# A change to a kernel

A Trainium2 kernel in raw Bass. Each change is traced through the code before it is run; then its result is given, and at the end why.

## The inputs

From the reference program:

~~~python
kernel_name = 'mk_flamingo_gated_d4_seqx_r4_8f46d0'
~~~

The reference program's inputs, by name, type and shape:

~~~text
x: float32 [4, 512, 256]
ctx_1024: float32 [4, 64, 256]
mask_Bx1xSxS2_if1: int32 [4, 1, 512, 64]
mask_Bx1xS2_if1: int32 [4, 1, 64]
g_xattn: float32 [4]
g_ffn: float32 [4]
L0_xattn_Wq: float32 [256, 256]
L0_xattn_Wk: float32 [256, 256]
L0_xattn_Wv: float32 [256, 256]
L0_xattn_Wo: float32 [256, 256]
L0_xattn_bo: float32 [256]
L0_ffn_gate_w: float32 [8, 256]
L0_ffn_we_gate: float32 [8, 256, 256]
L0_ffn_we_up: float32 [8, 256, 256]
L0_ffn_we_down: float32 [8, 256, 256]
L0_ffn_ws_gate: float32 [512, 256]
L0_ffn_ws_up: float32 [512, 256]
L0_ffn_ws_down: float32 [256, 512]
L1_xattn_in_proj_w: float32 [768, 256]
L1_xattn_in_proj_b: float32 [768]
L1_xattn_out_w: float32 [256, 256]
L1_xattn_out_b: float32 [256]
L1_ffn_w1: float32 [8, 704, 256]
L1_ffn_w2: float32 [8, 256, 704]
L1_ffn_w3: float32 [8, 704, 256]
L1_ffn_new_w1: float32 [1, 704, 256]
L1_ffn_new_w2: float32 [1, 256, 704]
L1_ffn_new_w3: float32 [1, 704, 256]
L1_ffn_gate_weight: float32 [8, 256]
L1_ffn_new_gate_weight: float32 [1, 256]
L1_ffn_gate_bias: float32 [1]
L2_xattn_Wq_c: float32 [256, 256]
L2_xattn_bq_c: float32 [256]
L2_xattn_Wk_s: float32 [256, 256]
L2_xattn_bk_s: float32 [256]
L2_xattn_Wv_s: float32 [256, 256]
L2_xattn_bv_s: float32 [256]
L2_xattn_Wq_s: float32 [256, 256]
L2_xattn_bq_s: float32 [256]
L2_xattn_Wk_c: float32 [256, 256]
L2_xattn_bk_c: float32 [256]
L2_xattn_Wv_c: float32 [256, 256]
L2_xattn_bv_c: float32 [256]
L2_xattn_Wg: float32 [256, 512]
L2_xattn_bg: float32 [256]
L2_ffn_norm_weight: float32 [256]
L2_ffn_router_weight: float32 [8, 256]
L2_ffn_gate_up_weight: float32 [8, 1408, 256]
L2_ffn_down_weight: float32 [8, 256, 704]
L2_ffn_residual_alpha: float32 []
L3_xattn_Wq: float32 [256, 256]
L3_xattn_bq: float32 [256]
L3_xattn_Wk: float32 [256, 256]
L3_xattn_bk: float32 [256]
L3_xattn_Wv: float32 [256, 256]
L3_xattn_bv: float32 [256]
L3_xattn_Wo: float32 [256, 256]
L3_xattn_bo: float32 [256]
L3_ffn_w_gate: int32 [768, 256]
L3_ffn_w_up: int32 [768, 256]
L3_ffn_w_down: int32 [256, 768]
~~~

## The kernel

This version passes the check below. Parts that the changes do not touch are left out, as marked.

~~~python
from contextlib import ExitStack
import concourse.bass as bass
from concourse import mybir
P = 128
F32 = mybir.dt.float32
F32R = mybir.dt.float32r
BF16 = mybir.dt.bfloat16
I32 = mybir.dt.int32
ALU = mybir.AluOpType
ACT = mybir.ActivationFunctionType
AX = mybir.AxisListType
B, S, D, SK = 4, 512, 256, 64
NT = B * S // P
TB = S // P
KC = D // P
LN_EPS = 1e-5
C_ID, C_TRI, C_ONE = 0, 128, 256
C_HB16 = 384
C_HB32 = 392
C_REV = 396
C_J = 405
C_WB = 445
C_CNT = 453
C_WBIAS = 501
C_INT = 549
NC = C_INT + 512
class Chain:
    def __init__(self, eng, sem):
        self.eng, self.sem, self.n = eng, sem, 0
    def add(self, ins):
        self.n += 1
        ins.then_inc(self.sem, 1)
    def wait(self):
        self.eng.wait_ge(self.sem, self.n)
    def link(self, ins):
        self.add(ins)
        self.wait()
class Core:
    def __init__(self, nc, ctx, ins, out):
        self.nc, self.ins, self.out, self.sems = nc, ins, out, []
        sb = lambda n, s, d=F32: ctx.enter_context(nc.sbuf_tensor(n, s, d))
# ... lines 42 to 53 left out
        self.ps = ctx.enter_context(nc.psum_tensor("ps", [P, 8, 512], F32))
        self.ident = self.cst[:, C_ID:C_ID + P]
        self.xs_dram = nc.dram_tensor("sorted_rows", (44 * P, D), F32).ap()
        self.y_dram = nc.dram_tensor("expert_rows", (44 * P, D), F32).ap()
        self.stored = nc.alloc_semaphore(name="output_stored")
        self.x_landed = [nc.alloc_semaphore(name=f"x_landed{b}") for b in range(B)]
    def load_x(self, eng, b):
        eng.dma_start(self.X[:, b * TB:(b + 1) * TB, :],
                      self.ins["x"][b * S:(b + 1) * S].rearrange("(t p) d -> p t d", p=P)).then_inc(self.x_landed[b], 16)
    def sem(self, name):
        self.sems.append(self.nc.alloc_semaphore(name=name))
        return self.sems[-1]
    def clear(self):
        self.nc.clear_and_free_semaphores(self.sems)
        self.nc.all_engine_barrier()
        self.sems = []
class Combine:
    DEPTH = 2 * TB
    def __init__(self, k, sb, sem):
        self.k, self.rows_valid = k, k.pending
        k.pending = 0
        self.rows = sb("gathered_rows", [P, self.DEPTH, 2, D])
        self.gathered = [sem(f"gathered{i}") for i in range(self.DEPTH)]
        self.first, self.added = sem("first_added"), sem("both_added")
    def pool_gather(self, pool, t):
        nc, k, i = self.k.nc, self.k, t % self.DEPTH
        if t >= self.DEPTH:
            pool.wait_ge(self.added, t - self.DEPTH + 1)
        for s in range(2):
            nc.gpsimd.indirect_dma_start(
                out=self.rows[:, i, s], out_offset=None, in_=k.y_dram[0:self.rows_valid],
                in_offset=bass.IndirectOffsetOnAxis(ap=k.slot[:, s, t:t + 1], axis=0)).then_inc(self.gathered[i], 16)
    def dve_add(self, dve, tiles):
        nc, k = self.k.nc, self.k
        for t in tiles:
            dve.wait_ge(self.gathered[t % self.DEPTH], 32 * (t // self.DEPTH + 1))
            nc.vector.scalar_tensor_tensor(k.X[:, t, :], self.rows[:, t % self.DEPTH, 0], k.wt[:, 0, t:t + 1],
                                           k.X[:, t, :], ALU.mult, ALU.add).then_inc(self.first, 1)
        for t in tiles:
            dve.wait_ge(self.first, t + 1)
            nc.vector.scalar_tensor_tensor(k.X[:, t, :], self.rows[:, t % self.DEPTH, 1], k.wt[:, 1, t:t + 1],
                                           k.X[:, t, :], ALU.mult, ALU.add).then_inc(self.added, 1)
class Norm:
# ... lines 97 to 105 left out
        self.step = sem(name + "_norm_step")
        self.xt_ready = sem(name + "_xt_ready")
# ... lines 108 to 115 left out
    def rsqrt(self, dve, v, y, t, hv, ti):
        nc, ch = self.k.nc, self.chain
        ch.add(nc.vector.tensor_scalar(hv, v, -0.5, None, ALU.mult))
        ch.link(nc.vector.tensor_scalar(ti, v.bitcast(I32), 1, None, ALU.logical_shift_right))
        ch.link(nc.vector.tensor_scalar(y.bitcast(I32), ti, -1.0, float(0x5F3759DF), ALU.mult, ALU.add))
        for _ in range(3):
            ch.link(nc.vector.tensor_tensor(t, y, y, ALU.mult))
            ch.link(nc.vector.tensor_tensor(t, t, hv, ALU.mult))
            ch.link(nc.vector.scalar_tensor_tensor(y, t, 1.5, y, ALU.add, ALU.mult))
    def pool_gather(self, pool, b):
        if self.combine:
            for t in range(b * TB, (b + 1) * TB):
                self.combine.pool_gather(pool, t)
# ... lines 129 to 141 left out
    def dve_rstd(self, dve, b, nb=1):
        nc, ch = self.k.nc, self.chain
        ch.wait()
        for t in range(b * TB, (b + nb) * TB):
            ch.add(nc.vector.bn_aggr(self.mv[:, t, :], self.st[:, t, :]))
        ch.wait()
        v = self.v[:, :, b * TB:(b + nb) * TB]
        ch.link(nc.vector.tensor_scalar(v[:, 0, :], self.mv[:, b * TB:(b + nb) * TB, 1], LN_EPS, None, ALU.add))
        self.rsqrt(dve, v[:, 0, :], v[:, 1, :], v[:, 2, :], v[:, 3, :], v[:, 4, :].bitcast(I32))
        dve.sem_inc(self.rstd_done, nb)
    def normalise(self, eng, t):
        k = self.k
        eng.tensor_scalar(k.XN[:, t, :], k.X[:, t, :], self.mv[:, t, 0:1], self.v[:, 1, t:t + 1],
                          ALU.subtract, ALU.mult).then_inc(self.normed, 1)
    def dve_norm(self, dve, b, nb=1):
        tiles = range(b * TB, (b + nb) * TB)
        self.dve_stats(dve, tiles)
        self.dve_rstd(dve, b, nb)
        for t in tiles:
            self.normalise(self.k.nc.vector, t)
    def pool_normalise(self, pool, b):
        pool.wait_ge(self.rstd_done, b + 1)
        for t in range(b * TB, (b + 1) * TB):
            self.normalise(self.k.nc.gpsimd, t)
    def pe_transpose(self, pe, b, bank):
        nc, k = self.k.nc, self.k
        if not self.reuse:
            pe.wait_ge(self.normed, TB * (b + 1))
        for c in range(KC):
            for i in range(TB):
                last = nc.tensor.transpose(k.ps[:, bank + c, i * P:(i + 1) * P],
                                           k.XN[:, b * TB + i, c * P:(c + 1) * P], k.ident)
        last.then_inc(self.xt_ready, 1)
    def act_evacuate(self, act, b, bank):
        nc, k = self.k.nc, self.k
        act.wait_ge(self.xt_ready, b + 1)
        dst = (self.xh if self.split else self.xf)[:, b % 2]
        nc.scalar.activation(dst, k.ps[:, bank:bank + KC, :], ACT.Copy).then_inc(self.xh_done, 1)
    def dve_low(self, dve, b, bank):
        nc, k = self.k.nc, self.k
        dve.wait_ge(self.xh_done, b + 1)
        nc.vector.tensor_tensor(self.xl[:, b % 2], k.ps[:, bank:bank + KC, :],
                                self.xh[:, b % 2].bitcast(F32), ALU.subtract).then_inc(self.xl_done, 1)
def matmul3(nc, out, lh, ll, rh, rl, start, stop):
    nc.tensor.matmul(out, ll, rh, start=start, stop=False)
    nc.tensor.matmul(out, lh, rl, start=False, stop=False)
    return nc.tensor.matmul(out, lh, rh, start=False, stop=stop)
# ... lines 189 to 194 left out
        def _(sp):
            sp.dma_start(k.cst[:], k.ins["cst"]).then_inc(loaded, 16)
            sp.dma_start(k.ctxT[:], k.ins["ctxT"]).then_inc(loaded, 16)
            k.load_x(sp, 0)
            sp.wait_ge(loaded, 32)
        @block.gpsimd
        def _(pool):
            pool.dma_start(k.graw[:, 0:4], k.ins["g_xattn"].unsqueeze(0).to_broadcast([P, 4])).then_inc(gates_loaded, 16)
            pool.dma_start(k.graw[:, 4:8], k.ins["g_ffn"].unsqueeze(0).to_broadcast([P, 4])).then_inc(gates_loaded, 16)
        @block.scalar
        def _(act):
            act.wait_ge(gates_loaded, 32)
            nc.scalar.activation(k.tg[:], k.graw[:], ACT.Tanh)
        @block.vector
        def _(dve):
            dve.wait_ge(loaded, 32)
            nc.vector.tensor_copy(k.idb[:], k.ident)
            nc.vector.tensor_copy(k.trib[:], k.cst[:, C_TRI:C_TRI + P])
            nc.vector.tensor_copy(k.oneb[:], k.cst[:, C_ONE:C_ONE + P])
def attention16(k, layer):
    nc, ps = k.nc, k.ps
# ... lines 216 to 218 left out
    with ExitStack() as ctx:
        sb = lambda n, s, d=F32: ctx.enter_context(nc.sbuf_tensor(f"{tag}_{n}", s, d))
        sem = lambda n: k.sem(f"{tag}_{n}")
        norm = Norm(k, sb, sem, "n", True, loading=not biased)
        W = sb("w", [P, 4, KC, D])
# ... lines 224 to 233 left out
        E = sb("e", [P, 2, 16, SK])
# ... lines 235 to 260 left out
        oth_done, otl_done, y_ready, y_done = sem("oth_done"), sem("otl_done"), sem("y_ready"), sem("y_done")
        bias_scaled, bias_added = sem("bias_scaled"), sem("bias_added")
        BT, BS, BP, BO = 0, 2, 4, 6
# ... lines 264 to 317 left out
            def queries(b):
                act.wait_ge(q_ready, b + 1)
                for c in range(KC):
                    if biased:
                        nc.scalar.activation(qT[:, b % 2, c], ps[:, BT + c, :], ACT.Identity,
                                             bias=bqk[:, 0, c:c + 1]).then_inc(q_done, 1)
                    else:
                        nc.scalar.activation(qT[:, b % 2, c], ps[:, BT + c, :], ACT.Copy).then_inc(q_done, 1)
# ... lines 326 to 347 left out
        def _(dve):
# ... lines 349 to 388 left out
            for i in range(NT + 2):
# ... lines 390 to 405 left out
                if 2 <= i:
                    u = i - 2
                    dve.wait_ge(y_ready, u + 1)
                    dve.wait_ge(bias_added, u + 1)
                    nc.vector.scalar_tensor_tensor(k.X[:, u, :], ps[:, BO + u % 2, D:2 * D], gate, k.X[:, u, :],
# ... lines 411 to 424 left out
        def _(pe):
# ... lines 426 to 443 left out
            def queries(b):
                pe.wait_ge(norm.xl_done, b + 1)
                if b == 0:
                    pe.wait_ge(wl_done, 1)
                for c in range(KC):
                    for j in range(KC):
                        last = matmul3(nc, ps[:, BT + c, :], wqh[:, j, c * P:(c + 1) * P], wql[:, j, c * P:(c + 1) * P],
                                       norm.xh[:, b % 2, j], norm.xl[:, b % 2, j], j == 0, j == KC - 1)
                last.then_inc(q_ready, 1)
            def scores(t):
                b = t // TB
                pe.wait_ge(q_done, KC * (b + 1))
                if t == 0:
                    pe.wait_ge(kbd_done, 2)
                    pe.wait_ge(dstep, 4 if not biased else 6)
                else:
                    pe.wait_ge(sub_done, t)
# ... lines 461 to 472 left out
            for i in range(NT + 2):
# ... lines 474 to 494 left out
                if 2 <= i:
# ... lines 496 to 499 left out
                    for j in range(KC):
                        last = matmul3(nc, ps[:, BO + u % 2, D:2 * D], oth[:, u % 2, j], otl[:, u % 2, j],
                                       woh[:, j], wol[:, j], j == 0, j == KC - 1)
                    last.then_inc(y_ready, 1)
                if 1 <= i <= NT:
                    u = i - 1
# ... lines 506 to 519 left out
def window_attention(k):
    nc, ps = k.nc, k.ps
    H, HD, WK = 8, 32, 12
    HW = H * WK
    gate = k.tg[:, 1:2]
    with ExitStack() as ctx:
        sb = lambda n, s, d=F32: ctx.enter_context(nc.sbuf_tensor(f"a1_{n}", s, d))
        sem = lambda n: k.sem(f"a1_{n}")
        norm = Norm(k, sb, sem, "n", True)
        W = sb("w", [P, 4, KC, D])
# ... lines 530 to 536 left out
        E = sb("e", [P, 2, TB * H, WK])
# ... lines 538 to 550 left out
        oth_done, otl_done, y_ready, y_done = sem("oth_done"), sem("otl_done"), sem("y_ready"), sem("y_done")
        bias_scaled, bias_added = sem("bias_scaled"), sem("bias_added")
        BT, BS, BP, BY, BO = 0, 2, 3, 4, 6
        block = ctx.enter_context(nc.Block())
        @block.sync
        def _(sp):
            sp.dma_start(W[:], k.ins["w_a1"]).then_inc(loaded, 16)
            sp.dma_start(brow[:], k.ins["bo_a1"].unsqueeze(0).to_broadcast([P, D])).then_inc(loaded, 16)
            sp.dma_start(bqk[:], k.ins["bqk_a1"]).then_inc(loaded, 16)
            sp.dma_start(bv[:], k.ins["bv_a1"].unsqueeze(0)).then_inc(loaded, 16)
            sp.wait_ge(loaded, 64)
        @block.gpsimd
        def _(pool):
            norm.pool_gather(pool, 0)
            norm.pool_gather(pool, 1)
            pool.wait_ge(loaded, 64)
            nc.gpsimd.tensor_scalar(brow[:], brow[:], gate, 0.0, ALU.mult, ALU.add).then_inc(bias_scaled, 1)
            pool.wait_ge(bias_scaled, 1)
            for b in range(B):
                for t in range(b * TB, (b + 1) * TB):
                    pool.wait_ge(norm.normed, t + 1)
                    nc.gpsimd.tensor_tensor(k.X[:, t, :], k.X[:, t, :], brow[:], ALU.add).then_inc(bias_added, 1)
                if b + 2 < B:
                    norm.pool_gather(pool, b + 2)
# ... lines 575 to 583 left out
            def queries(b):
                norm.act_evacuate(act, b, BT)
                act.wait_ge(q_ready, b + 1)
                for c in range(KC):
                    nc.scalar.activation(qT[:, b % 2, c], ps[:, BT + c, :], ACT.Identity,
                                         bias=bqk[:, 0, c:c + 1]).then_inc(q_done, 1)
# ... lines 590 to 600 left out
        def _(dve):
# ... lines 602 to 629 left out
            for b in range(B):
# ... lines 631 to 650 left out
                nc.vector.tensor_tensor(otl[:, b % 2], ps[:, BO:BO + KC, :], oth[:, b % 2].bitcast(F32),
                                        ALU.subtract).then_inc(otl_done, 1)
                dve.wait_ge(y_ready, b + 1)
                dve.wait_ge(bias_added, TB * (b + 1))
                xb = k.X[:, b * TB:(b + 1) * TB, :]
                nc.vector.scalar_tensor_tensor(xb, ps[:, BY:BY + 2, :].rearrange("p a (t d) -> p (a t) d", t=2), gate, xb,
                                               ALU.mult, ALU.add).then_inc(y_done, 1)
        @block.tensor
        def _(pe):
            pe.wait_ge(loaded, 64)
            pe.wait_ge(ctxw_done, 1)
            for c in range(KC):
                for j in range(KC):
                    last = nc.tensor.matmul(ps[:, BY + c, 0:B * WK].rearrange("p (b s) -> p b s", b=B),
                                            W[:, 1, j, c * P:(c + 1) * P], ctxw[:, j, :, 0, :],
                                            start=(j == 0), stop=(j == KC - 1))
            last.then_inc(k_ready, 1)
            norm.pe_transpose(pe, 0, BT)
            for b in range(B):
# ... lines 670 to 672 left out
                for j in range(KC):
                    nc.tensor.matmul(out, ctxw[:, j, b].rearrange("p h s -> p (h s)"), W[:, 2, j, :],
                                     start=(j == 0), stop=False)
                nc.tensor.matmul(out, k.cst[0:1, C_ONE:C_ONE + HW], bv[:], start=False, stop=True).then_inc(v_ready, 1)
            for i in range(B + 1):
                if i < B:
# ... lines 679 to 683 left out
                    for c in range(KC):
                        for j in range(KC):
                            last = matmul3(nc, ps[:, BT + c, :], wqh[:, j, c * P:(c + 1) * P],
                                           wql[:, j, c * P:(c + 1) * P], norm.xh[:, i % 2, j], norm.xl[:, i % 2, j],
                                           j == 0, j == KC - 1)
                    last.then_inc(q_ready, 1)
# ... lines 690 to 694 left out
                    for t in range(TB):
                        for c in range(KC):
                            at = t * HW + c * HW // 2
                            last = nc.tensor.matmul(ps[:, BS, at:at + HW // 2], qT[:, i % 2, c, t * P:(t + 1) * P],
                                                    kbd[:, c, i].rearrange("p h s -> p (h s)"), start=True, stop=True)
                    last.then_inc(s_ready, 1)
                if i >= 1:
# ... lines 702 to 715 left out
                    for c in range(KC):
                        last = nc.tensor.matmul(ps[:, BO + c, :],
                                                vbd[:, b].rearrange("p h d -> p (h d)")[:, c * P:(c + 1) * P],
                                                pT[:, b % 2], start=True, stop=True)
                    last.then_inc(ot_ready, 1)
                    pe.wait_ge(otl_done, b + 1)
# ... lines 722 to 726 left out
                    for t in range(TB):
                        for j in range(KC):
                            last = matmul3(nc, ps[:, BY + t // 2, (t % 2) * D:(t % 2 + 1) * D],
                                           oth[:, b % 2, j, t * P:(t + 1) * P], otl[:, b % 2, j, t * P:(t + 1) * P],
                                           woh[:, j], wol[:, j], j == 0, j == KC - 1)
                    last.then_inc(y_ready, 1)
def experts_ffn(k, layer):
    with ExitStack() as ctx:
        hid = 256 if layer == 0 else 704
        m = Experts(k, ctx, layer, 9 if layer == 1 else 8, hid)
        route(k, m)
        if layer == 0:
            dense_ffn(k, 0, m)
        run_experts(k, m)
    k.pending = m.tiles * P
class Experts:
    def __init__(self, k, ctx, layer, n, hid):
        nc = k.nc
        self.layer, self.n, self.hid = layer, n, hid
        self.tag = f"f{layer}"
        self.tiles = (B * S * 2 - n) // P + n
        self.halves = 2 if hid > 512 else 1
        self.hcols = hid // self.halves
        self.chunks = -(-hid // P)
        self.wcols = KC * 2 * hid + self.chunks * D
        sb = lambda n, s, d=F32: ctx.enter_context(nc.sbuf_tensor(f"{self.tag}_{n}", s, d))
        sem = lambda n: k.sem(f"{self.tag}_{n}")
# ... lines 754 to 757 left out
        self.raw = sb("raw", [P, 2, self.wcols])
        self.wh = sb("wh", [P, 2, self.wcols], F32R)
        self.wl = sb("wl", [P, 2, self.wcols], F32R)
        self.raw_landed = [sem("raw_landed0"), sem("raw_landed1")]
        self.slot_done, self.scattered = sem("slot_done"), sem("scattered")
        self.w_hi, self.w_ready = sem("weights_hi"), sem("weights_ready")
    def pool_scatter(self, k, pool):
        for s in range(2):
            pool.wait_ge(self.slot_done, s + 1)
            for t in range(NT):
                k.nc.gpsimd.indirect_dma_start(
                    out=k.xs_dram, out_offset=bass.IndirectOffsetOnAxis(ap=k.slot[:, s, t:t + 1], axis=0),
                    in_=k.XN[:, t, :], in_offset=None).then_inc(self.scattered, 16)
    def pool_load(self, k, e):
        k.nc.gpsimd.dma_start(self.raw[:, e % 2], k.ins[f"we_{self.tag}"][e]).then_inc(self.raw_landed[e % 2], 16)
    def pool_split(self, k, pool, e):
        nc, raw, b = k.nc, self.raw, e % 2
        pool.wait_ge(self.raw_landed[b], 16 * (e // 2 + 1))
        nc.gpsimd.tensor_scalar(self.wh[:, b], raw[:, b], 1.0, 0.0, ALU.mult, ALU.add).then_inc(self.w_hi, 1)
        pool.wait_ge(self.w_hi, e + 1)
        nc.gpsimd.tensor_tensor(self.wl[:, b], raw[:, b], self.wh[:, b].bitcast(F32),
                                ALU.subtract).then_inc(self.w_ready, 1)
def route(k, m):
    nc, ps, n, layer = k.nc, k.ps, m.n, m.layer
    with ExitStack() as ctx:
        sb = lambda n, s, d=F32: ctx.enter_context(nc.sbuf_tensor(f"r{layer}_{n}", s, d))
# ... lines 784 to 787 left out
        L, M = sb("L", [P, NT, n]), sb("M", [P, NT + 1, n], BF16)
        Q, R = sb("Q", [P, NT, n]), sb("R", [P, NT, n])
# ... lines 790 to 801 left out
        BT, BL, BC = (0, 4), 2, 3
        block = ctx.enter_context(nc.Block())
        @block.sync
        def _(sp):
            sp.dma_start(gate_w[:], k.ins[f"gate_f{layer}"]).then_inc(loaded, 16)
            if layer == 1:
                sp.dma_start(extra[:, 0:n], k.ins["gbias_f1"].unsqueeze(0).to_broadcast([P, n])).then_inc(loaded, 16)
            if layer == 2:
                sp.dma_start(extra[:, 0:D], k.ins["nw_f2"].unsqueeze(0).to_broadcast([P, D])).then_inc(loaded, 16)
                sp.dma_start(extra[:, D:D + 1], k.ins["alpha_f2"].unsqueeze(0).to_broadcast([P, 1])).then_inc(loaded, 16)
            sp.wait_ge(loaded, 16 * n_loads)
        @block.gpsimd
        def _(pool):
            pool.wait_ge(loaded, 16 * n_loads)
            m.pool_load(k, 0)
            m.pool_load(k, 1)
            m.pool_split(k, pool, 0)
            m.pool_split(k, pool, 1)
            if layer:
                m.pool_scatter(k, pool)
        @block.scalar
        def _(act):
            for b in range(B):
                if b >= 2:
                    act.wait_ge(xt_used, b - 1)
                norm.act_evacuate(act, b, BT[b % 2])
            act.wait_ge(exp_in, 1)
            nc.scalar.activation(L[:], L[:], ACT.Exp, scale=-1.0 if layer == 1 else 1.0).then_inc(exp_out, 1)
        @block.tensor
        def _(pe):
            def transpose(b):
                if b >= 2:
                    pe.wait_ge(norm.xh_done, b - 1)
                if layer == 2:
                    pe.wait_ge(rescaled, TB * (b + 1))
                norm.pe_transpose(pe, b, BT[b % 2])
# ... lines 838 to 851 left out
            nc.tensor.matmul(ps[:, BC, 0:(NT + 1) * n], k.trib[:], M[:].rearrange("p t e -> p (t e)"),
                             start=True, stop=False)
            for t in range(NT):
                out = ps[:, BC, (t + 1) * n:(NT + 1) * n].rearrange("p (t e) -> p t e", e=n)
# ... lines 856 to 859 left out
        def _(dve):
            ch = Chain(dve, dstep)
            norm.chain = Chain(dve, norm.step)
            for b in range(B):
                batch = range(b * TB, (b + 1) * TB)
# ... lines 865 to 868 left out
                norm.dve_rstd(dve, b)
                at = slice(b * TB, (b + 1) * TB)
                var, rstd, r = norm.mv[:, at, 1], norm.v[:, 1, at], rr[:, :, at]
                ch.link(nc.vector.tensor_tensor(r[:, 0], rstd, rstd, ALU.mult))
                ch.link(nc.vector.tensor_tensor(r[:, 0], r[:, 0], var, ALU.mult))
# ... lines 874 to 915 left out
            def choose(score, top, mask):
                ch.link(nc.vector.tensor_reduce(top, score, AX.X, ALU.max))
                ch.link(nc.vector.tensor_tensor(R[:], score, row(top), ALU.is_equal))
                ch.link(nc.vector.tensor_tensor(R[:], R[:], rev, ALU.mult))
                ch.link(nc.vector.tensor_reduce(v[:, 7], R[:], AX.X, ALU.max))
                ch.link(nc.vector.tensor_tensor(mask, R[:], row(v[:, 7]), ALU.is_equal))
# ... lines 922 to 960 left out
def run_experts(k, m):
    nc, ps, n = k.nc, k.ps, m.n
    NJ, NH, HC, NC_ = m.tiles, m.halves, m.hcols, m.chunks
    last_k = m.hid - (NC_ - 1) * P
    with ExitStack() as ctx:
        sb = lambda n, s, d=F32: ctx.enter_context(nc.sbuf_tensor(f"e{m.layer}_{n}", s, d))
        sem = lambda n: k.sem(f"e{m.layer}_{n}")
        xs = sb("xs", [P, 2, D])
        xh, xl = sb("xh", [P, 2, KC, P], F32R), sb("xl", [P, 2, KC, P], F32R)
        sg = sb("sg", [P, 2, HC])
        h = sb("h", [P, 2, m.hid])
        hth, htl = sb("hth", [P, 2, NC_, P], F32R), sb("htl", [P, 2, NC_, P], F32R)
        y = sb("y", [P, 2, D])
        buffer_free = sem("buffer_free")
        landed, stored = [sem("landed0"), sem("landed1")], [sem("stored0"), sem("stored1")]
        xt_ready, xh_done, xl_done = sem("xt_ready"), sem("xh_done"), sem("xl_done")
        g_ready, sg_done, h_done = sem("g_ready"), sem("sg_done"), sem("h_done")
        ht_ready, hth_done, htl_done = sem("ht_ready"), sem("hth_done"), sem("htl_done")
        y_ready, y_done = sem("y_ready"), sem("y_done")
        BG, BH, BX, BY = 0, 4, 6, 7
        gu = lambda w: w[:, :, 0:KC * 2 * m.hid].rearrange("p b (c f) -> p b c f", c=KC)
        dn = lambda w: w[:, :, KC * 2 * m.hid:].rearrange("p b (c f) -> p b c f", f=D)
        rounds = (NJ - 1) // 2
        rest = NJ - 1 - 2 * rounds
        xrows = k.xs_dram.rearrange("(j p) d -> p j d", p=P)
        yrows = k.y_dram.rearrange("(j p) d -> p j d", p=P)
        block = ctx.enter_context(nc.Block())
        @block.gpsimd
        def _(pool):
            m.pool_load(k, 2)
            m.pool_load(k, 3)
            for e in range(2, n):
                end = pool.value_load(m.done_at[0:1, e - 2:e - 1], min_val=1, max_val=NJ + 1)
                pool.wait_ge(y_ready, end)
                pool.sem_inc(buffer_free, 1)
                m.pool_split(k, pool, e)
                if e + 2 < n:
                    pool.wait_ge(m.w_ready, e + 1)
                    m.pool_load(k, e + 2)
        @block.sync
        def _(sp):
            for p in range(2):
                sp.sem_inc(stored[p], 16)
            sp.wait_ge(m.scattered, 2 * NT * 16)
            for j in range(2):
                sp.dma_start(xs[:, j], xrows[:, j]).then_inc(landed[j], 16)
            def step(j, p, load=True):
                if load:
                    sp.wait_ge(xt_ready, j + 1)
                    sp.dma_start(xs[:, p], xrows[:, bass.ds(j + 2, 1), :] .rearrange("p o d -> p (o d)")).then_inc(landed[p], 16)
                sp.wait_ge(y_done, j + 1)
                sp.dma_start(yrows[:, bass.ds(j, 1), :].rearrange("p o d -> p (o d)"), y[:, p]).then_inc(stored[p], 16)
            pairs = (NJ - 2) // 2
            with sp.Fori(0, 2 * pairs, 2) as j:
                for u in range(2):
                    step(j + u, u)
            for j in range(2 * pairs, NJ):
                step(j, j % 2, load=(j + 2 < NJ + 1 - rest))
            for p in range(2):
                sp.wait_ge(stored[p], 16 * ((NJ + 1 - p) // 2) + 16)
        @block.scalar
        def _(act):
            def x_high(j, p):
                act.wait_ge(xt_ready, j + 1)
                nc.scalar.activation(xh[:, p], ps[:, BX, 0:D].rearrange("p (c q) -> p c q", c=KC),
                                     ACT.Copy).then_inc(xh_done, 1)
            def silu(j, p):
                for i in range(NH):
                    g = NH * j + i
                    q = i if NH == 2 else p
                    act.wait_ge(g_ready, g + 1)
                    nc.scalar.activation(sg[:, q], ps[:, BG + 2 * q, 0:HC], ACT.Silu).then_inc(sg_done, 1)
            def output(j, p):
                act.wait_ge(y_ready, j + 2)
                act.wait_ge(stored[p], j // 2 * 16 + 16 if isinstance(j, int) else (j - p) * 8 + 16)
                nc.scalar.activation(y[:, p], ps[:, BY, 0:D], ACT.Copy).then_inc(y_done, 1)
            def h_high(j, p):
                act.wait_ge(ht_ready, j + 1)
                full = NC_ if last_k == P else NC_ - 1
                src = ps[:, BH:BH + 2, :].rearrange("p a (c q) -> p (a c) q", q=P)
                ins = nc.scalar.activation(hth[:, p, 0:full], src[:, 0:full], ACT.Copy)
                if full < NC_:
                    ins = nc.scalar.activation(hth[0:last_k, p, full], src[0:last_k, full], ACT.Copy)
                ins.then_inc(hth_done, 1)
            def step(j, p, more=True):
                silu(j, p)
                if more:
                    x_high(j + 1, 1 - p)
                if not isinstance(j, int) or j >= 1:
                    output(j - 1, 1 - p)
                h_high(j, p)
            x_high(0, 0)
            for j in range(1):
                step(0, 0)
            with act.Fori(1, 1 + 2 * rounds, 2) as j:
                for u in range(2):
                    step(j + u, 1 - u)
            if rest:
                step(NJ - 1, (NJ - 1) % 2, more=False)
            output(NJ - 1, (NJ - 1) % 2)
        @block.vector
        def _(dve):
            def x_low(j, p):
                dve.wait_ge(xh_done, j + 1)
                nc.vector.tensor_tensor(xl[:, p], ps[:, BX, 0:D].rearrange("p (c q) -> p c q", c=KC),
                                        xh[:, p].bitcast(F32), ALU.subtract).then_inc(xl_done, 1)
            def step(j, p, more=True):
                for i in range(NH):
                    q = i if NH == 2 else p
                    dve.wait_ge(sg_done, NH * j + i + 1)
                    nc.vector.tensor_tensor(h[:, p, i * HC:(i + 1) * HC], ps[:, BG + 2 * q + 1, 0:HC], sg[:, q],
                                            ALU.mult).then_inc(h_done, 1)
                if more:
                    x_low(j + 1, 1 - p)
                dve.wait_ge(hth_done, j + 1)
                full = NC_ if last_k == P else NC_ - 1
                src = ps[:, BH:BH + 2, :].rearrange("p a (c q) -> p (a c) q", q=P)
                ins = nc.vector.tensor_tensor(htl[:, p, 0:full], src[:, 0:full], hth[:, p, 0:full].bitcast(F32),
                                              ALU.subtract)
                if full < NC_:
                    ins = nc.vector.tensor_tensor(htl[0:last_k, p, full], src[0:last_k, full],
                                                  hth[0:last_k, p, full].bitcast(F32), ALU.subtract)
                ins.then_inc(htl_done, 1)
            x_low(0, 0)
            step(0, 0)
            with dve.Fori(1, 1 + 2 * rounds, 2) as j:
                for u in range(2):
                    step(j + u, 1 - u)
            if rest:
                step(NJ - 1, (NJ - 1) % 2, more=False)
        @block.tensor
        def _(pe):
            pe.sem_inc(y_ready, 1)
            def buffer(j):
                at = bass.ds(j, 1)
                return pe.value_load(m.buffer_of[0:1, at], min_val=0, max_val=1)
            def x_transpose(j, p):
                pe.wait_ge(landed[p], 16 * (j // 2 + 1) if isinstance(j, int) else (j - p) * 8 + 16)
                if not isinstance(j, int) or j >= 1:
                    pe.wait_ge(xl_done, j)
                for c in range(KC):
                    last = nc.tensor.transpose(ps[:, BX, c * P:(c + 1) * P], xs[:, p, c * P:(c + 1) * P], k.ident)
                last.then_inc(xt_ready, 1)
            def gate_up(j, p):
                e = pe.value_load(m.expert_of[0:1, bass.ds(j, 1)], min_val=0, max_val=n - 1)
                b = bass.ds(buffer(j), 1)
                pe.wait_ge(m.w_ready, e + 1)
                pe.wait_ge(xl_done, j + 1)
                for i in range(NH):
                    g = NH * j + i
                    q = i if NH == 2 else p
                    if not isinstance(j, int) or g >= 2:
                        pe.wait_ge(h_done, g - 1)
                    for s in range(2):
                        at = s * m.hid + i * HC
                        for c in range(KC):
                            last = matmul3(nc, ps[:, BG + 2 * q + s, 0:HC], xh[:, p, c], xl[:, p, c],
                                           gu(m.wh)[:, b, c, at:at + HC].rearrange("p o f -> p (o f)"),
                                           gu(m.wl)[:, b, c, at:at + HC].rearrange("p o f -> p (o f)"),
                                           c == 0, c == KC - 1)
                    last.then_inc(g_ready, 1)
            def down(j, p):
                b = bass.ds(buffer(j), 1)
                pe.wait_ge(htl_done, j + 1)
                if not isinstance(j, int) or j >= 1:
                    pe.wait_ge(y_done, j)
                for c in range(NC_):
                    r = P if c < NC_ - 1 else last_k
                    last = matmul3(nc, ps[:, BY, 0:D], hth[0:r, p, c], htl[0:r, p, c],
                                   dn(m.wh)[0:r, b, c].rearrange("p o f -> p (o f)"),
                                   dn(m.wl)[0:r, b, c].rearrange("p o f -> p (o f)"), c == 0, c == NC_ - 1)
                last.then_inc(y_ready, 1)
            def h_transpose(j, p):
                pe.wait_ge(h_done, NH * j + NH)
                if not isinstance(j, int) or j >= 1:
                    pe.wait_ge(htl_done, j)
                for c in range(NC_):
                    r = P if c < NC_ - 1 else last_k
                    last = nc.tensor.transpose(ps[0:r, BH + c // 4, (c % 4) * P:(c % 4 + 1) * P],
                                               h[:, p, c * P:c * P + r], k.ident)
                last.then_inc(ht_ready, 1)
            def step(j, p, more=True):
                gate_up(j, p)
                if more:
                    x_transpose(j + 1, 1 - p)
                if not isinstance(j, int) or j >= 1:
                    down(j - 1, 1 - p)
                h_transpose(j, p)
            x_transpose(0, 0)
            step(0, 0)
            with pe.Fori(1, 1 + 2 * rounds, 2) as j:
                for u in range(2):
                    step(j + u, 1 - u)
            if rest:
                step(NJ - 1, (NJ - 1) % 2, more=False)
            down(NJ - 1, (NJ - 1) % 2)
def dense_ffn(k, layer=3, m=None):
    nc, ps = k.nc, k.ps
    quantised = layer == 3
    hid = 768 if quantised else 512
    nch = hid // P
    gate = k.tg[:, 4 + layer:5 + layer]
    with ExitStack() as ctx:
        sb = lambda n, s, d=F32: ctx.enter_context(nc.sbuf_tensor(f"d{layer}_{n}", s, d))
        sem = lambda n: k.sem(f"d{layer}_{n}")
        norm = Norm(k, sb, sem, "n", True, reuse=not quantised)
        wgu, wdn = sb("wgu", [P, KC, 2 * hid]), sb("wdn", [P, nch, D])
        gh, gl = sb("gh", [P, KC, 2 * hid], F32R), sb("gl", [P, KC, 2 * hid], F32R)
        dh, dl = sb("dh", [P, nch, D], F32R), sb("dl", [P, nch, D], F32R)
        sg, h = sb("sg", [P, 2, S]), sb("h", [P, 2, S])
        hh, hl = sb("hh", [P, 2, nch, S], F32R), sb("hl", [P, 2, nch, S], F32R)
        loaded = [sem("loaded_gate_up"), sem("loaded_down")]
        stored = k.stored
        scaled, whi, wlo = sem("weights_scaled"), sem("weights_hi"), sem("weights_lo")
        g_ready, sg_done, h_done = sem("g_ready"), sem("sg_done"), sem("h_done")
        hh_done, hl_done, y_ready, y_done = sem("hh_done"), sem("hl_done"), sem("y_ready"), sem("y_done")
        BT, BG, BY = 0, 2, 6
        block = ctx.enter_context(nc.Block())
# ... lines 1179 to 1192 left out
        def weights_low(eng, i):
            w, hi, lo = ((wgu, gh, gl), (wdn, dh, dl))[i]
            eng.wait_ge(whi, i + 1)
            eng.tensor_tensor(lo[:], w[:], hi[:].bitcast(F32), ALU.subtract).then_inc(wlo, 1)
        def hidden_low(eng, g):
            b, c = g // nch, g % nch
            eng.wait_ge(hh_done, g + 1)
            eng.tensor_tensor(hl[:, b % 2, c], h[:, g % 2], hh[:, b % 2, c].bitcast(F32),
                              ALU.subtract).then_inc(hl_done, 1)
        @block.gpsimd
        def _(pool):
            if quantised:
                weights_low(nc.gpsimd, 0)
                weights_low(nc.gpsimd, 1)
                for g in range(B * nch):
                    hidden_low(nc.gpsimd, g)
            else:
                m.pool_scatter(k, pool)
        @block.scalar
        def _(act):
# ... lines 1213 to 1219 left out
            for g in range(B * nch + 1):
                if g < B * nch:
                    act.wait_ge(g_ready, g + 1)
                    if g >= 2:
                        act.wait_ge(h_done, g - 1)
                    nc.scalar.activation(sg[:, g % 2], ps[:, BG + 2 * (g % 2), :], ACT.Silu).then_inc(sg_done, 1)
                    if g % nch == 1 and g // nch + 1 < B:
                        norm.act_evacuate(act, g // nch + 1, BT)
                if g >= 1:
                    u = g - 1
                    act.wait_ge(h_done, u + 1)
                    nc.scalar.activation(hh[:, (u // nch) % 2, u % nch], h[:, u % 2], ACT.Copy).then_inc(hh_done, 1)
        @block.vector
        def _(dve):
# ... lines 1234 to 1240 left out
            norm.dve_low(dve, 0, BT)
            if not quantised:
                weights_low(nc.vector, 1)
            def outputs(b):
                for t in range(b * TB, (b + 1) * TB):
                    dve.wait_ge(y_ready, t + 1)
                    nc.vector.scalar_tensor_tensor(k.X[:, t, :], ps[:, BY + t % 2, 0:D], gate, k.X[:, t, :],
                                                   ALU.mult, ALU.add).then_inc(y_done, 1)
            for b in range(B):
                for c in range(nch):
                    g = b * nch + c
                    dve.wait_ge(sg_done, g + 1)
                    if g >= 2:
                        dve.wait_ge(hl_done, g - 1)
                    nc.vector.tensor_tensor(h[:, g % 2], ps[:, BG + 2 * (g % 2) + 1, :], sg[:, g % 2],
                                            ALU.mult).then_inc(h_done, 1)
                    if not quantised and g:
                        hidden_low(nc.vector, g - 1)
                    if quantised and c == 0 and b + 1 < B:
# ... lines 1260 to 1262 left out
                    if c == 1 and b >= 1:
                        outputs(b - 1)
            if not quantised:
                hidden_low(nc.vector, B * nch - 1)
            outputs(B - 1)
        @block.tensor
        def _(pe):
            def outputs(b):
                pe.wait_ge(hl_done, nch * (b + 1))
                pe.wait_ge(wlo, 2)
                for t in range(b * TB, (b + 1) * TB):
                    if t >= 2:
                        pe.wait_ge(y_done, t - 1)
                    q = slice((t % TB) * P, (t % TB + 1) * P)
                    for c in range(nch):
                        last = matmul3(nc, ps[:, BY + t % 2, 0:D], hh[:, b % 2, c, q], hl[:, b % 2, c, q],
                                       dh[:, c], dl[:, c], c == 0, c == nch - 1)
                    last.then_inc(y_ready, 1)
            norm.pe_transpose(pe, 0, BT)
            pe.wait_ge(wlo, 1)
            for b in range(B):
                pe.wait_ge(norm.xl_done, b + 1)
                for c in range(nch):
                    g = b * nch + c
                    if g >= 2:
                        pe.wait_ge(h_done, g - 1)
                    for s in range(2):
                        for j in range(KC):
                            at = slice(s * hid + c * P, s * hid + (c + 1) * P)
                            last = matmul3(nc, ps[:, BG + 2 * (g % 2) + s, :], gh[:, j, at], gl[:, j, at],
                                           norm.xh[:, b % 2, j], norm.xl[:, b % 2, j], j == 0, j == KC - 1)
                    last.then_inc(g_ready, 1)
                    if c == 0 and b + 1 < B:
                        norm.pe_transpose(pe, b + 1, BT)
# ... lines 1297 to 1299 left out
def two_way_attention(k):
    nc, ps = k.nc, k.ps
    gate = k.tg[:, 2:3]
    QC, KS, VS, QS, KCH, VC = range(6)
    with ExitStack() as ctx:
        sb = lambda n, s, d=F32: ctx.enter_context(nc.sbuf_tensor(f"a2_{n}", s, d))
        sem = lambda n: k.sem(f"a2_{n}")
        norm = Norm(k, sb, sem, "n", True)
        W = sb("w", [P, 6, KC, D])
        WG = sb("wg", [P, 4, D])
        Wh, Wl = sb("wh", [P, 3, KC, D], F32R), sb("wl", [P, 3, KC, D], F32R)
        bt = sb("bt", [P, 4, KC])
        br = sb("br", [1, 3 * D])
# ... lines 1313 to 1341 left out
        def _(sp):
            sp.dma_start(W[:], k.ins["w_a2"]).then_inc(loaded, 16)
            sp.dma_start(WG[:], k.ins["wg_a2"]).then_inc(loaded, 16)
            sp.dma_start(bt[:], k.ins["bt_a2"]).then_inc(loaded, 16)
            sp.dma_start(br[:], k.ins["br_a2"].unsqueeze(0)).then_inc(loaded, 16)
            sp.wait_ge(loaded, 64)
        @block.gpsimd
        def _(pool):
            norm.pool_gather(pool, 0)
            norm.pool_gather(pool, 1)
            for i, w in enumerate((QC, KCH, VC)):
                pool.wait_ge(whi, i + 1)
                nc.gpsimd.tensor_tensor(Wl[:, i], W[:, w], Wh[:, i].bitcast(F32), ALU.subtract).then_inc(wl_done, 1)
            norm.pool_gather(pool, 2)
            norm.pool_gather(pool, 3)
# ... lines 1357 to 1445 left out
        def _(pe):
# ... lines 1447 to 1456 left out
            for b in range(B):
# ... lines 1458 to 1462 left out
                nc.tensor.matmul(ps[0:SK, 6 + b % 2, 0:D], ones[:, 0:SK], br[:, 0:D], start=False,
                                 stop=True).then_inc(vs_ready, 1)
            def project(i, b):
                for c in range(KC):
                    for j in range(KC):
                        last = matmul3(nc, ps[:, c, :], Wh[:, i, j, c * P:(c + 1) * P], Wl[:, i, j, c * P:(c + 1) * P],
                                       norm.xh[:, b % 2, j], norm.xl[:, b % 2, j], j == 0, j == KC - 1)
                return last
            for b in range(B):
# ... lines 1472 to 1530 left out
                for i in range(TB):
# ... lines 1532 to 1541 left out
                    nc.tensor.matmul(ps[:, 7, 0:D], p1T[:, q], vs[:, b], start=True, stop=True)
                    nc.tensor.matmul(ps[:, 7, D:2 * D], interp[:, q], s2c[:], start=True, stop=True).then_inc(mix_ready, 1)
STAGES = [
    lambda k: attention16(k, 0), lambda k: experts_ffn(k, 0), window_attention, lambda k: experts_ffn(k, 1),
    two_way_attention, lambda k: experts_ffn(k, 2), lambda k: attention16(k, 3), dense_ffn,
]
def build(nc, ins, out):
    with ExitStack() as ctx:
        k = Core(nc, ctx, ins, out)
        prologue(k)
        for stage in STAGES:
            k.clear()
            stage(k)
# ... lines 1555 to 1611 left out
    def experts(gate, up, down):
        n, hid, _ = gate.shape
        gu = np.concatenate([gate, up], 1).transpose(0, 2, 1).reshape(n, KC, P, 2 * hid).transpose(0, 2, 1, 3)
        chunks = -(-hid // P)
        dn = np.zeros((n, chunks * P, D), np.float32)
        dn[:, :hid] = down.transpose(0, 2, 1)
        dn = dn.reshape(n, chunks, P, D).transpose(0, 2, 1, 3)
        return np.concatenate([gu.reshape(n, P, -1), dn.reshape(n, P, -1)], 2)
# ... lines 1620 to 1636 left out
def kernel(**inputs):
    import concourse.bacc as bacc
    from concourse.bass_utils import run_bass_kernel_spmd
    nc = bacc.Bacc("TRN2", target_bir_lowering=False, num_devices=1)
    arrays = _arrays(inputs)
    aps = {n: nc.dram_tensor(f"in_{n}", v.shape, mybir.dt.from_np(v.dtype), kind="ExternalInput").ap()
           for n, v in arrays.items()}
    out = nc.dram_tensor("out_x", (B * S, D), F32, kind="ExternalOutput").ap()
    build(nc, aps, out)
    r = run_bass_kernel_spmd(nc, [{f"in_{n}": v for n, v in arrays.items()}], core_ids=[0])
    return r.results[0]["out_x"].reshape(B, S, D)
~~~

## The check

Each version is built for the chip and then run in the instruction-level simulator with its race detector on. The run must end, and the outputs must be finite and agree with the reference within bounds. A version can fail by a data race, a semaphore race, a deadlock, NaN or inf, wrong values, a read of memory that it has not written, or a refusal by the build. The simulator fills memory that was never written with NaN and refuses most reads of bytes that still belong to an earlier tile.

## Change 1, to the kernel above

~~~diff
--- before.py
+++ after.py
@@ -1004,18 +1004,23 @@
             sp.wait_ge(m.scattered, 2 * NT * 16)
             for j in range(2):
                 sp.dma_start(xs[:, j], xrows[:, j]).then_inc(landed[j], 16)
-            def step(j, p, load=True):
-                if load:
-                    sp.wait_ge(xt_ready, j + 1)
-                    sp.dma_start(xs[:, p], xrows[:, bass.ds(j + 2, 1), :] .rearrange("p o d -> p (o d)")).then_inc(landed[p], 16)
+            def load(j, p):
+                sp.wait_ge(xt_ready, j - 1)
+                sp.dma_start(xs[:, p], xrows[:, bass.ds(j, 1), :].rearrange("p o d -> p (o d)")).then_inc(landed[p], 16)
+            def store(j, p):
                 sp.wait_ge(y_done, j + 1)
                 sp.dma_start(yrows[:, bass.ds(j, 1), :].rearrange("p o d -> p (o d)"), y[:, p]).then_inc(stored[p], 16)
-            pairs = (NJ - 2) // 2
+            load(2, 0)
+            load(3, 1)
+            pairs = (NJ - 4) // 2
             with sp.Fori(0, 2 * pairs, 2) as j:
                 for u in range(2):
-                    step(j + u, u)
+                    load(j + (4 + u), u)
+                    store(j + u, u)
             for j in range(2 * pairs, NJ):
-                step(j, j % 2, load=(j + 2 < NJ + 1 - rest))
+                if j + 4 < NJ:
+                    load(j + 4, j % 2)
+                store(j, j % 2)
             for p in range(2):
                 sp.wait_ge(stored[p], 16 * ((NJ + 1 - p) // 2) + 16)
         @block.scalar
@@ -1101,35 +1106,42 @@
                 for c in range(KC):
                     last = nc.tensor.transpose(ps[:, BX, c * P:(c + 1) * P], xs[:, p, c * P:(c + 1) * P], k.ident)
                 last.then_inc(xt_ready, 1)
+            def either(b, program):
+                with pe.If(b == 0):
+                    program(0)
+                with pe.Else():
+                    program(1)
             def gate_up(j, p):
                 e = pe.value_load(m.expert_of[0:1, bass.ds(j, 1)], min_val=0, max_val=n - 1)
-                b = bass.ds(buffer(j), 1)
+                b = buffer(j)
                 pe.wait_ge(m.w_ready, e + 1)
                 pe.wait_ge(xl_done, j + 1)
-                for i in range(NH):
-                    g = NH * j + i
-                    q = i if NH == 2 else p
-                    if not isinstance(j, int) or g >= 2:
-                        pe.wait_ge(h_done, g - 1)
-                    for s in range(2):
-                        at = s * m.hid + i * HC
-                        for c in range(KC):
-                            last = matmul3(nc, ps[:, BG + 2 * q + s, 0:HC], xh[:, p, c], xl[:, p, c],
-                                           gu(m.wh)[:, b, c, at:at + HC].rearrange("p o f -> p (o f)"),
-                                           gu(m.wl)[:, b, c, at:at + HC].rearrange("p o f -> p (o f)"),
-                                           c == 0, c == KC - 1)
-                    last.then_inc(g_ready, 1)
+                def program(b):
+                    for i in range(NH):
+                        g = NH * j + i
+                        q = i if NH == 2 else p
+                        if not isinstance(j, int) or g >= 2:
+                            pe.wait_ge(h_done, g - 1)
+                        for s in range(2):
+                            at = s * m.hid + i * HC
+                            for c in range(KC):
+                                last = matmul3(nc, ps[:, BG + 2 * q + s, 0:HC], xh[:, p, c], xl[:, p, c],
+                                               gu(m.wh)[:, b, c, at:at + HC], gu(m.wl)[:, b, c, at:at + HC],
+                                               c == 0, c == KC - 1)
+                        last.then_inc(g_ready, 1)
+                either(b, program)
             def down(j, p):
-                b = bass.ds(buffer(j), 1)
+                b = buffer(j)
                 pe.wait_ge(htl_done, j + 1)
                 if not isinstance(j, int) or j >= 1:
                     pe.wait_ge(y_done, j)
-                for c in range(NC_):
-                    r = P if c < NC_ - 1 else last_k
-                    last = matmul3(nc, ps[:, BY, 0:D], hth[0:r, p, c], htl[0:r, p, c],
-                                   dn(m.wh)[0:r, b, c].rearrange("p o f -> p (o f)"),
-                                   dn(m.wl)[0:r, b, c].rearrange("p o f -> p (o f)"), c == 0, c == NC_ - 1)
-                last.then_inc(y_ready, 1)
+                def program(b):
+                    for c in range(NC_):
+                        r = P if c < NC_ - 1 else last_k
+                        last = matmul3(nc, ps[:, BY, 0:D], hth[0:r, p, c], htl[0:r, p, c], dn(m.wh)[0:r, b, c],
+                                       dn(m.wl)[0:r, b, c], c == 0, c == NC_ - 1)
+                    last.then_inc(y_ready, 1)
+                either(b, program)
             def h_transpose(j, p):
                 pe.wait_ge(h_done, NH * j + NH)
                 if not isinstance(j, int) or j >= 1:
~~~

### Trace

1. The hunks in order.
   - SP hunk: `step(j, p, load=True)` splits into `load(j, p)` and `store(j, p)`. `load(2, 0)` and `load(3, 1)` run before the loop, `pairs` becomes `(NJ - 4) // 2`, the loop body loads `j + (4 + u)` and stores `j + u`, and the tail loads under `if j + 4 < NJ`. It touches `xs` slots 0/1, `y`, DRAM `xrows`/`yrows`, and the semaphores `xt_ready`, `landed`, `y_done` and `stored`.
   - PE hunk: a new `either(b, program)` with `pe.If(b == 0)` and `pe.Else()`. `gate_up` and `down` place their matmuls in `program(b)` with a constant 0 or 1 as weight buffer, so `m.wh`/`m.wl` are indexed statically and the `p o f -> p (o f)` rearranges go. Banks BG.. and BY, and `h_done`, `g_ready` and `y_ready`, are touched inside the branches.

2. Sizes per layer. `self.tiles = (B * S * 2 - n) // P + n`.
   - Layer 0, n = 8: 4088 // 128 = 31, so NJ = 39.
   - Layer 1, n = 9: 4087 // 128 = 31, so NJ = 40.
   - Layer 2, n = 8: NJ = 39.
   - `rounds = (NJ - 1) // 2` and `rest = NJ - 1 - 2 * rounds`. NJ = 39 gives rounds 19, rest 0; NJ = 40 gives rounds 19, rest 1.

3. Slot reuse on `xs`. Can `load(j, p)` overwrite a tile that is still to be read? It waits `sp.wait_ge(xt_ready, j - 1)`. `xt_ready` is incremented once per `x_transpose`, on its last transpose, so value j - 1 means tile j - 2 was transposed. That is the previous holder of slot j % 2. For load(2, 0) the value is 1 (tile 0); for load(3, 1) it is 2 (tile 1). In the loop at j = 10, u = 1, load(15, 1) waits 14, so tile 13 is done. The Trainium skill's TensorE page states that MATMULs complete in program order, so the increment on the last transpose covers the earlier one. No overwrite.

4. Two DMAs on one `landed[p]`. The Trainium skill's DMA page warns that two transfers in flight sharing a semaphore can let a wait pass early. Here load(j) is issued only after tile j - 2 was transposed, and that transpose followed `pe.wait_ge(landed[p], ...)` for the full count of tile j - 2. Only one load per slot is in flight. For j = 4: landed[0] holds 32 before load(4), and the consumer wants (4 // 2 + 1) * 16 = 48. Counts agree.

5. Does placing `load(j + 4)` before `store(j)` make a cycle in mid-run? load(j + 4) needs `xt_ready` j + 3, which is x_transpose(j + 2) in PE `step(j + 1)`. That step comes after down(j - 1), which needs `y_done` j - 1, that is output(j - 2). Output(j - 2) on ACT needs `stored` for tile j - 4, and store(j - 4) is already issued. Gate_up(j + 1) needs xl_done j + 2 and `h_done` from earlier tiles; h_transpose(j) needs h_done of tile j, hence ACT silu(j), which follows ACT step(j - 1) and output(j - 2). ACT x_high(j + 1) precedes output(j - 1), and output(j - 1) needs store(j - 3), also issued. Nothing in the chain needs store(j). No mid-run cycle.

6. Which tiles are loaded at NJ = 39? Initial loads: 0, 1, then 2, 3. pairs = 35 // 2 = 17, so j runs 0, 2, ..., 32 and the loads are 4 to 37. The stores are 0 to 33. Tail j = 34..38: `if j + 4 < NJ` holds for 34 (38 < 39), loading 38 into slot 0; for 35, 39 < 39 is false. The last tile loaded is 38. Loads into slot 1 are 1, 3, ..., 37: 19 loads, so landed[1] ends at 304.

7. Which tiles does PE transpose at NJ = 39? `x_transpose(0, 0)`; `step(0, 0)` transposes 1; then `pe.Fori(1, 1 + 2 * rounds, 2)` is Fori(1, 39, 2), j = 1, 3, ..., 37. Its last trip, u = 1, calls `step(38, 0)` with `more=True` as default, so `x_transpose(39, 1)` runs. In it j is a runtime value, so the wait is `(j - p) * 8 + 16` = (39 - 1) * 8 + 16 = 320 on landed[1]. Step 6 gives 304.

8. Is that transpose a quirk that the old code fed? The old tail read `load=(j + 2 < NJ + 1 - rest)`. With rest 0 this is j + 2 < 40, so j = 37 loaded tile 39, giving landed[1] = 320. `xs_dram` has 44 tiles, so tile 39 is in bounds. The old guard's `+ 1 - rest` supplied exactly the extra tile; the new guard `j + 4 < NJ` lacks it. ACT and DVE do the same extra work: `x_high(j + 1, 1 - p)` with j = 38 waits `xt_ready` 40, and `x_low` waits `xh_done` 40.

9. What follows the missed increment? PE stops in x_transpose(39), before `down(37)`, `h_transpose(38)` and `down(38)`. ACT stops in x_high(39), waiting for xt_ready 40 while it stands at 39, before output(37). So `y_done` stays at 37, and SP's store(37) waits for 38. Pool waits only on `y_ready`, which does not produce landed[1]. No other engine increments landed[1]. All of this holds on every schedule.

10. Layer 1, NJ = 40: pairs = 18, loop loads 4..39, and tail j = 36..39 loads none. PE Fori goes to j = 38, which transposes 39, and the rest step has `more=False`. Counts close at 40 tiles, but layer 0 comes before it.

11. The branch hunk. Does each branch issue the same counts? `either` runs one program of two, each with its own `h_done` waits, NH increments of `g_ready` or one of `y_ready`, so each tile contributes the same as before. `m.wh[:, b, c, at:at + HC]` with an integer b gives [P, HC], the shape that the rearrange produced, with the same row bytes. `buffer(j)` loads 0 or 1, both covered. Weight reads remain behind `pe.wait_ge(m.w_ready, e + 1)`, outside the branch. In `down`, the waits on htl_done and y_done also stay outside. The builder's `pe.If` on a loaded register is not printed; nothing printed shows that it is refused.

12. Final `stored` waits at NJ = 39 would be 16 * 20 + 16 for slot 0 and 16 * 19 + 16 for slot 1, matching 20 even and 19 odd tiles plus the initial 16. These are right but never reached.

13. Weighing. The slot reuse and the reordering close, and the branches look equivalent with a small residual doubt about the builder. The missing load of tile 39 is certain in the first expert stage, where NJ = 39: PE waits for landed[1] ≥ 320 with 304 as the most that can arrive. The forecast is a hang in layer 0's `run_experts`.

Verdict before the run: it deadlocks (chance of passing: 3 in 100).

### Result

The version deadlocked.

~~~text
DeadlockException: Deadlock detected!
simulate(): machine quiescent with 8 timeline(s) still parked — deadlock:
  The program has branches, so an instruction said to be still to come may never run.
  Core 0: PE is stuck at I-3118 (EventSemaphore, just before kernel.py:1107): e0_landed1 (Sem145) is 304 and must be >= 320. Everything found on this core that adds to it has run; SP I-2770 (DMACopy, kernel.py:1009) is the last in program order.
  Core 0: ACT is stuck at I-2834 (Activation, kernel.py:1030): e0_xt_ready (Sem148) is 39 and must be >= 40. PE I-3019 (Matmult, kernel.py:1107) adds 1 on each pass of its loop, and PE is stuck in that loop at I-3118; 1 more instruction would add to it.
  Core 0: SP is stuck at I-2790 (DMACopy, kernel.py:1012): e0_y_done (Sem158) is 37 and must be >= 38. ACT I-2826 (Activation, kernel.py:1041) adds 1 on each pass of its loop, and ACT is stuck in that loop at I-2834; 2 more instructions would add to it.
  Core 0: DVE is stuck at I-2875 (TensorTensor, kernel.py:1070): e0_xh_done (Sem149) is 39 and must be >= 40. ACT I-2817 (Activation, kernel.py:1030) adds 1 on each pass of its loop, and ACT is stuck in that loop at I-2834; 1 more instruction would add to it.
  Core 0: PL is stuck at I-3195 (EventSemaphore, just before kernel.py:67): barrier_Pool_Activation_PE_DVE_SP_gather (Sem96) is 0 and must be >= 4. PE I-3188 (Drain, just after kernel.py:188) would add 1, but comes 46 instru
~~~

## Trying a fix

Steps 7 to 9 found this fault. PE parks at `e0_landed1` 304 of 320, because `if j + 4 < NJ` stops at tile 38 while `x_transpose(39, 1)` runs. The parked ACT, DVE and SP lines follow from it. The tail must load tile 39 only where `rest` is 0.

~~~diff
--- before.py
+++ after.py
@@ -1019,5 +1019,5 @@
                     store(j + u, u)
             for j in range(2 * pairs, NJ):
-                if j + 4 < NJ:
+                if j + 4 < NJ + 1 - rest:
                     load(j + 4, j % 2)
                 store(j, j % 2)
~~~

With NJ = 39 the tail pass j = 35 loads tile 39 into slot 1, so `landed[1]` reaches 320; that load waits for `xt_ready` 38, hence tile 37 is transposed and the slot is free. With NJ = 40 and `rest` 1 the guard is as before, and all 40 tiles load. The extra tile 39 was read by the passing kernel too. What remains is a fault in the branches in the later expert layers, which the first run never reached. Chance of passing: 90 in 100.

The patched version passed the check.

The pass confirms that the missing load was the fault, and that the branches hold through layers 1 and 2, which the first run never reached; the patched version was not run on a chip. The patch cures the fault. The only wait it adds is the one inside the restored load of tile 39, which keeps slot 1 safe. The split of `load` and `store`, the earlier loads and the static weight buffers all stay. No run tested the SP hunk or the PE hunk alone.

## Why change 1 failed

The deciding rule comes from the code: SP must load every tile that the paired compute loops transpose, including the surplus one when `rest` is 0. The original guard `load=(j + 2 < NJ + 1 - rest)` protected this by loading it at j = 37. A chip would hang too (not run), because no instruction can add the missing 16. The Trainium skill's page on debugging hangs lists unsatisfiable semaphore waits as a cause.

The trace in hindsight. The forecast was right, by the real cause. Steps 6 and 7 decided it, and step 8 rightly found the old guard's extra tile.

Step 9 is false in "Pool waits only on `y_ready`". Pool also waits on `raw_landed` and `w_hi` in `pool_split`, and on `m.w_ready` before a further load. None of these needs `landed[1]`, and the message shows Pool at the barrier, so the finding stands.

Step 11 left open whether the builder takes `pe.If`. The failing version got through the build into simulation, and the patched version passes with the branches unchanged, which settles it for this check. That pass also supports the slot-reuse and ordering closures of steps 3 to 5.

To carry over. When a producer's prefetch distance or loop tail changes, list the last tiles it loads and the last tiles the consumer's unrolled loop waits for, for both parities of the tile count. Count any surplus iteration that the old guard fed.
